# A change to a kernel

A Trainium2 kernel in raw Bass. Each change is traced through the code before it is run; then its result is given, and at the end why.

## The kernel

This version passes the check below. Parts that the changes do not touch are left out, as marked.

~~~python
import numpy as np
import concourse.bass as bass
from concourse import mybir
from contextlib import ExitStack
F32 = mybir.dt.float32
F32R = mybir.dt.float32r
I32 = mybir.dt.int32
ACT = mybir.ActivationFunctionType
ALU = mybir.AluOpType
AX = mybir.AxisListType
P = 128
BATCH, T, DM = 4, 1024, 256
N = 64
# ... lines 14 to 16 left out
TOK = BATCH * T
TILES = TOK // P
KEYS, HEADS, HD = 64, 16, 16
HID = 1024
BLK = 512
NBLK = TOK // BLK
TPB = BLK // P
EPS = 1e-5
DH = DM // P
HC = HID // P
# ... lines 27 to 29 left out
def mixer_program(nc, ctx, a, t):
    def sb(name, shape, dt=F32):
        return ctx.enter_context(nc.sbuf_tensor(name, shape, dt))
    def sem(name):
        return ctx.enter_context(nc.semaphore(name))
    V = sb("V", [P, DM, BC])
    Vf = V[:, :, :].rearrange("p d c -> p (d c)")
    V4 = V[:, :, :].rearrange("p d (b c) -> p d b c", b=BATCH)
    xres = sb("xres", [P, TILES, DM])
# ... lines 39 to 45 stand in the diff
    a64 = sb("a64", [N, DM])
    woT = sb("woT", [P, DH, DM])
# ... lines 48 to 54 left out
    ng = sb("ng", [P, 2, TILES])
    mhalf = sb("mhalf", [P, 2, 4])
    edit = sb("edit", [P, 2, DM])
# ... lines 58 to 66 stand in the diff
    EE = [ring[:, 1024 * (2 + k):1024 * (3 + k)] for k in range(2)]
    yT = [ring[:, 1024 * k:1024 * (k + 1)] for k in range(2)]
    zb = [ring[:, 1024 * (2 + k):1024 * (3 + k)] for k in range(2)]
    pair = t["pair"]
    coefT = pair[3][:, 0:512]
    alT = pair[3][:, 0:DM]
    wT = pair[3][:, 512:512 + P]
# ... lines 74 to 107 stand in the diff
        e.dma_start(EE[p][0:L, :], bass.AP(t["alS_h"], g * (GRP * N), [[0, L], [1, GRP * N]])).then_inc(A_in[p], 16)
# ... lines 109 to 144 stand in the diff
        e.wait_ge(kr_pad, 16)
        for g in range(2):
            al_load(e, g, g)
            tg_load(e, g, g)
        with e.Fori(1, NGRP // 2) as it:
            for p in range(2):
                e.wait_ge(h_ps, 4 * it + (2 * p - 2))
# ... lines 152 to 171 stand in the diff
        e.memset(rev[:, :], 0.0).then_inc(const, 1)
        e.memset(ones[:, :], 1.0).then_inc(const, 1)
        e.memset(mhalf[:, :], -0.5).then_inc(const, 1)
        e.iota(esc[:, :], [[0, 1]], base=-L, channel_multiplier=1, allow_small_or_imprecise_dtypes=True).then_inc(const, 1)
# ... lines 176 to 192 left out
        def gamma(g):
# ... lines 194 to 212 left out
        with e.Fori(0, NBLK // 2) as it:
            for p in range(2):
                e.wait_ge(zb_rdy, 8 * it + 4 * (p + 1))
                for j in range(4):
                    v = zb[p][:, j * DM:(j + 1) * DM]
# ... lines 218 to 240 stand in the diff
                tile = 4 * g + j
                e.wait_ge(zt_free, tile + 1)
                e.activation(zt[:, j, :].unsqueeze(1), xres[:, bass.ds(tile, 1), :], ACT.Identity,
                             bias=ng[:, 1, bass.ds(tile, 1)], scale=rs[:, 1, bass.ds(tile, 1)]).then_inc(z_rdy, 1)
# ... lines 245 to 248 left out
        for u in range(8):
# ... lines 250 to 252 left out
            e.activation(ksb[:, u % 4, :], kps[u % 2], ACT.Copy).then_inc(k_ev, 1)
            if u >= 1:
                row_store(u - 1)
# ... lines 256 to 268 stand in the diff
        def decays(p, turn):
            e.wait_ge(A_in[p], 16 * turn)
            e.activation(EE[p][0:L, :], EE[p][0:L, :], ACT.Exp, scale=esc[:, :]).then_inc(e_rdy, 1)
        def entries(g, p):
            e.activation(TG[p][N:P, :], Vf[N:P, bass.ds(g * (GRP * L), GRP * L)], ACT.Copy).then_inc(g_cp, 1)
# ... lines 274 to 305 left out
    def _(e):
# ... lines 307 to 361 left out
        for row, c in ((0, P), (N, 0)):
# ... lines 363 to 367 left out
        e.wait_ge(bc_in, 48)
# ... lines 369 to 374 left out
                to_chunks(2 * k + q, 3)
# ... lines 376 to 382 stand in the diff
            for j in range(4):
                to_chunks(g, j)
        e.wait_ge(zt_free, TILES + 4)
        for k in range(2):
            e.memset(dec[0:N, k, :].rearrange("p (b c) -> p b c", c=CH)[:, :, 0], 0.0).then_inc(dec0, 1)
        e.wait_ge(dec0, 2)
        e.memset(dec[N:P, 0, 0:1], 0.0).then_inc(x1_rdy, 1)
# ... lines 390 to 410 left out
    def _(e):
        e.wait_ge(const, 8)
        e.wait_ge(coef, 6)
# ... lines 414 to 436 stand in the diff
            if u >= 2:
                e.wait_ge(k_ev, u - 1)
            row = 0 if u < 4 else N
            for q in range(4):
# ... lines 441 to 453 stand in the diff
            e.wait_ge(*first_wait)
            for c in range(OCT):
                rhs = V4[:, bass.ds(o8 + c, 1), :, 0:CH - 1].rearrange("p a b c -> p (a b) c")
# ... lines 457 to 492 left out
        def project(i):
# ... lines 494 to 496 left out
            for j in range(TPB):
                for h in range(DH):
# ... lines 499 to 505 stand in the diff
            if i + 1 < NBLK:
                y_transposes(i + 1)
            project(i)
def attention_ffn_program(nc, ctx, a, t):
    def sb(name, shape, dt=F32):
        return ctx.enter_context(nc.sbuf_tensor(name, shape, dt))
    def sem(name):
        return ctx.enter_context(nc.semaphore(name))
# ... lines 514 to 521 stand in the diff
    prob = sb("prob", [P, 2, BLK])
# ... lines 523 to 529 stand in the diff
    mv = sb("mv2", [P, TPB, 2])
# ... lines 531 to 625 stand in the diff
        e.dma_start(bit_row, t["flag_col"].rearrange("p o -> o p")).then_inc(S["row_in"], 16)
        out_store(NBLK - 1)
        e.wait_ge(S["out_st"], 16 * NBLK)
    @block.gpsimd
    def _(e):
        e.memset(hmask[:, :], 1.0).then_inc(S["mk"], 1)
        e.memset(mh, -0.5).then_inc(S["mk"], 1)
        e.wait_ge(S["mk"], 2)
        for d in range(2):
            half = hmask[64 * d:64 * d + 64, :]
            e.affine_select(out=half, in_=half, compare_op=ALU.is_ge, fill=0.0, base=0, pattern=[[-HD, 4]], channel_multiplier=1).then_inc(S["mk"], 1)
        e.wait_ge(S["mk"], 4)
        for d in range(2):
            half = hmask[64 * d:64 * d + 64, :]
            e.affine_select(out=half, in_=half, compare_op=ALU.is_ge, fill=0.0, base=HD - 1, pattern=[[HD, 4]], channel_multiplier=-1).then_inc(S["mk"], 1)
        e.wait_ge(S["mk"], 6)
        def rstd(n):
            e.wait_ge(S["var_rdy"], n + 1)
            e.tensor_tensor(rs, ve, mh, ALU.pow).then_inc(S["rstd"], 1)
# ... lines 645 to 649 left out
        def keys(j):
            e.wait_ge(S["sc_ps"], 4 * j)
            for h in range(DH):
                src = keysT[:, bass.ds(j % NBLK // (T // BLK) * (DH * KEYS) + h * KEYS, KEYS)].unsqueeze(1).to_broadcast([P, 4, KEYS])
# ... lines 654 to 659 left out
                e.sem_inc(S["step_g2"], 1)
# ... lines 661 to 677 left out
        e.wait_ge(S["xbo_in"], 16)
        out_bias(0)
        keys(1)
        rstd(1)
        with e.Fori(0, NBLK - 1) as i:
            body(i, True)
# ... lines 684 to 701 stand in the diff
        def q_evac(j):
            e.wait_ge(S["nat_t"], 2 * j + 1)
            e.activation(qa[:, :, :].rearrange("p a t -> p (a t)"), pair[3][:, :], ACT.Copy).then_inc(S["t_ev"], 1)
# ... lines 705 to 732 left out
        def hidden(i, s):
            dst = h2 if s < HC else h1
# ... lines 735 to 738 left out
            e.activation(vb[:, s % 2, :], h_ps[s % 4], ACT.Gelu, scale=sc)
# ... lines 740 to 746 stand in the diff
            turns = 9 * i + 4
            table(ACT.Silu, turns)
            gated(i, attn)
# ... lines 750 to 752 left out
            for s in range(2 * HC):
# ... lines 754 to 760 left out
                if attn and s in VALUES_AT:
                    av_evac(j, VALUES_AT.index(s))
            out_evac(i, 0)
# ... lines 764 to 784 stand in the diff
        body(NBLK - 1, False)
    @block.vector
    def _(e):
        e.memset(bits[:, :], 0).then_inc(S["checked"], 1)
        e.memset(warm[:, :], 0.0).then_inc(S["vb0"], 1)
# ... lines 790 to 794 left out
            e.sem_inc(S["step_v2"], 1)
# ... lines 796 to 798 left out
            e.tensor_scalar_add(ve, mv[:, :, 1], EPS).then_inc(S["var_rdy"], 1)
# ... lines 800 to 803 left out
                e.tensor_scalar(nat[:, m, :], x1t[:, m * DM:(m + 1) * DM], mv[:, m, 0:1], rs[:, m:m + 1], ALU.subtract, ALU.mult).then_inc(S["nat_rdy"], 1)
# ... lines 805 to 825 left out
        def residual(j):
            e.wait_ge(S["wo_ps"], j + 1)
            e.wait_ge(S["x1b"], 4 * j + 4)
            e.tensor_tensor(x1t[:, :], pair[3][:, :], x1t[:, :], ALU.add).then_inc(S["x2_rdy"], 1)
# ... lines 830 to 833 left out
        def low(i, n, dst):
# ... lines 835 to 848 stand in the diff
                e.wait_ge(S["x1_in"], 16 * j)
                stats(2 * j)
            for m in range(HC):
                e.wait_ge(S["sg_rdy"], 8 * i + (m + 1))
                e.wait_ge(S["lo"], 24 * i + max(m - 1, 0))
                e.scalar_tensor_tensor(vb[:, m % 2, :], pair[m % 2][:, 512:1024], sc2[:, m:m + 1], sg[:, m % 2, :],
                                       ALU.mult, ALU.mult).then_inc(S["v_rdy"], 1)
# ... lines 856 to 864 left out
            for s in range(2 * HC):
# ... lines 866 to 870 left out
                if attn and s + 2 in TURN:
                    normalised(j, TURN.index(s + 2))
                if attn and s == 13:
                    residual(j)
# ... lines 875 to 891 stand in the diff
        stats(0)
# ... lines 893 to 903 left out
        with e.Fori(0, NBLK - 1) as i:
            body(i, True)
# ... lines 906 to 918 stand in the diff
                for m in range(TPB):
                    ins = e.transpose(pair[3][:, k * BLK + m * P:k * BLK + (m + 1) * P], nat[:, m, k * P:(k + 1) * P], ident[:, :])
            ins.then_inc(S["nat_t"], 1)
# ... lines 922 to 964 left out
        def gated(i, m):
# ... lines 966 to 968 left out
            elif m >= 2:
                e.wait_ge(S["v_rdy"], 8 * i + (m - 1))
            for g, w in enumerate((w1T, w2T)):
                for k in range(DH):
                    for part in range(2):
                        ins = e.matmul(pair[m % 2][:, 512 * g:512 * g + 512], w[:, k, m * P:(m + 1) * P], zT[part][:, k * BLK:(k + 1) * BLK],
# ... lines 975 to 980 stand in the diff
                    e.wait_ge(S["lo"], 24 * i + (HC * (s // HC) + k + 1))
                for part in range(2):
                    ins = e.matmul(bank, w[:, k, m * P:(m + 1) * P], src[part][:, k, :],
# ... lines 984 to 1002 left out
        def body(i, attn):
# ... lines 1004 to 1021 left out
            if attn:
# ... lines 1023 to 1048 stand in the diff
def exact_weights_program(nc, ctx, a, t):
    def sb(name, shape, dt=F32):
# ... lines 1051 to 1059 stand in the diff
    xt = sb("xtX", [P, TPB * DM])
    nat = sb("natX", [P, TPB, DM])
    sg = sb("sgX", [P, 2, BLK])
    st = sb("stX", [P, TPB, 6])
    mv = sb("mvX", [P, TPB, 2])
    lnv = sb("lnvX", [P, 3, TPB])
    ve, rs, mh = lnv[:, 0, :], lnv[:, 1, :], lnv[:, 2, :]
# ... lines 1067 to 1105 stand in the diff
        with e.If(needed(e)):
            e.memset(mh, -0.5).then_inc(half, 1)
            e.wait_ge(half, 1)
            with e.Fori(0, NBLK) as i:
                e.wait_ge(var_rdy, i + 1)
                e.tensor_tensor(rs, ve, mh, ALU.pow).then_inc(rstd, 1)
# ... lines 1112 to 1130 stand in the diff
                for m in range(HC):
                    e.wait_ge(mm, 26 * i + (m + 1))
                    e.wait_ge(gate_rdy, 8 * i + max(m - 1, 0))
                    e.activation(sg[:, m % 2, :], pair[m % 2][:, 0:512], ACT.Silu, scale=sc1[:, m:m + 1]).then_inc(sg_rdy, 1)
# ... lines 1135 to 1142 left out
    def _(e):
        with e.If(needed(e)):
            with e.Fori(0, NBLK) as i:
# ... lines 1146 to 1155 left out
                for m in range(TPB):
                    e.tensor_scalar(nat[:, m, :], xt[:, m * DM:(m + 1) * DM], mv[:, m, 0:1], rs[:, m:m + 1], ALU.subtract, ALU.mult).then_inc(nat_rdy, 1)
                for m in range(HC):
                    e.wait_ge(sg_rdy, 8 * i + (m + 1))
                    e.scalar_tensor_tensor(ha[:, m, :], pair[m % 2][:, 512:1024], sc2[:, m:m + 1], sg[:, m % 2, :], ALU.mult, ALU.mult).then_inc(gate_rdy, 1)
                e.wait_ge(o_t, i + 1)
                e.tensor_tensor(xt[:, :], pair[1][:, :], xt[:, :], ALU.add).then_inc(fin, 1)
# ... lines 1163 to 1185 stand in the diff
                return ins
            with e.Fori(0, NBLK) as i:
                e.wait_ge(nat_rdy, 4 * i + 4)
# ... lines 1189 to 1191 left out
                ins.then_inc(nat_t, 1)
# ... lines 1193 to 1203 left out
                for s in range(2 * HC):
# ... lines 1205 to 1210 left out
                    src = ha if s < HC else hb
                    product(turned["h1" if s < HC else "h2"], lambda k: src[:, k, :], s % HC, HC, h_ps[s % 4]).then_inc(mm, 1)
                for m in range(DH):
                    e.wait_ge(act_rdy, 16 * i + 2 * HC)
                    product(turned["w3"], lambda k: ha[:, k, :], m, HC, h_ps[m]).then_inc(mm, 1)
# ... lines 1216 to 1220 left out
def decoder_layer(nc, a):
# ... lines 1222 to 1240 stand in the diff
            with ExitStack() as one:
                mixer_program(nc, one, a, t)
            with ExitStack() as two:
# ... lines 1244 to 1264 stand in the diff
~~~

## The check

Each version is built for the chip and then run in the instruction-level simulator with its race detector on. The run must end, and the outputs must be finite and agree with the reference within bounds. A version can fail by a data race, a semaphore race, a deadlock, NaN or inf, wrong values, a read of memory that it has not written, or a refusal by the build. The simulator fills memory that was never written with NaN and refuses most reads of bytes that still belong to an earlier tile.

## Change 1, to the kernel above

~~~diff
--- before.py
+++ after.py
@@ -39,7 +39,6 @@
     ring = sb("ring", [P, 4096])
     dec = sb("dec", [P, 2, OCT * BC])
     zt = dec[:, :, :].rearrange("p a (b m) -> p (a b) m", b=2)
-    stage = sb("stage", [P, 2, 1024])
     gam = sb("gam", [P, DM])
     bet = sb("bet", [P, DM])
     bo = sb("bo", [P, DM])
@@ -58,9 +57,8 @@
     dtc = sb("dtc", [P, 4])
     pk = ring[:, 0:6 * P].rearrange("p (k d) -> p k d", k=6)
     ksb = ring[:, 0:2048].rearrange("p (a m) -> p a m", a=4)
-    natA = ring[:, 3072:3200].rearrange("p (h n) -> p h n", h=DH)
-    natB = ring[:, 3200:3328].rearrange("p (h n) -> p h n", h=DH)
-    natC = ring[:, 3328:3456].rearrange("p (h n) -> p h n", h=DH)
+    natABC = ring[:, 3072:3456].rearrange("p (v h n) -> p v h n", v=3, h=DH)
+    natA, natB, natC = natABC[:, 0], natABC[:, 1], natABC[:, 2]
     al3 = ring[:, 3456:3648].rearrange("p (u n) -> p u n", u=3)
     w10 = ring[:, 3712:3840].rearrange("p (u n) -> p u n", u=2)
     TG = [ring[:, 1024 * k:1024 * (k + 1)] for k in range(2)]
@@ -74,34 +72,24 @@
     hps = [pair[1][:, 512 * k:512 * (k + 1)] for k in range(2)]
     yps = [pair[2][:, 512 * k:512 * (k + 1)] for k in range(2)]
     kps = [pair[3][:, 512 * k:512 * (k + 1)] for k in range(2)]
-    wps = [pair[0], pair[2]]
     ident = t["ident"]
     kr, alS, x1d = t["kr"], t["alS"], t["x1d"]
-    ahead_w2 = [t[n][:, :, :].rearrange("p a (c k) -> p (a c) k", c=2) for n in ("vb", "sg")]
-    context = ahead_w2[0][0:KEYS]
-    coef_in, bc_in, x_in, d_in, scl_in = (sem(n) for n in ("coef_in", "bc_in", "x_in", "d_in", "scl_in"))
+    coef_in, bc_in, x_in, d_in = (sem(n) for n in ("coef_in", "bc_in", "x_in", "d_in"))
     const, exps, coef, al_st = sem("const"), sem("exps"), sem("coef"), sem("al_st")
     coef_t, pk_done, g_row, k_ps, k_ev, d_add = (sem(n) for n in ("coef_t", "pk_done", "g_row", "k_ps", "k_ev", "d_add"))
     kr_st = [sem(f"kr_st{k}") for k in range(4)]
     kr_pad = sem("kr_pad")
     nm_rdy, stat, aggr, var_rdy, powd, z_rdy, z_g, zt_free = (sem(n) for n in ("nm_rdy", "stat", "aggr", "var_rdy", "powd", "z_rdy", "z_g", "zt_free"))
-    w_in = [sem("w_in0"), sem("w_in1")]
-    w_t, w_ev = sem("w_t"), sem("w_ev")
+    w_in, wo_in = sem("w_in"), sem("wo_in")
     A_in, T_in = [sem("A_in0"), sem("A_in1")], [sem("T_in0"), sem("T_in1")]
     t_mask, e_rdy, g_cp, h_ps, h_scan, dec_rdy = (sem(n) for n in ("t_mask", "e_rdy", "g_cp", "h_ps", "h_scan", "dec_rdy"))
     y_ps, y_out, dec0, ezero = sem("y_ps"), sem("y_out"), sem("dec0"), sem("ezero")
     y_t, y_tev, pr_ps, zb_rdy, zb_b, x1a, x1_rdy = (sem(n) for n in ("y_t", "y_tev", "pr_ps", "zb_rdy", "zb_b", "x1a", "x1_rdy"))
     x1_st = [sem("x1_st0"), sem("x1_st1")]
     g_moved = sem("g_moved")
-    c_in, c_t, c_ev, ahead = sem("c_in"), sem("c_t"), sem("c_ev"), sem("ahead")
+    ahead = sem("ahead")
     step_v, step_t, step_g = (sem(n) for n in ("step_v", "step_t", "step_g"))
-    w1v = a["w1"].rearrange("(u c p) k -> u p c k", c=4, p=P)
-    h1v = a["h1"].rearrange("(u p) k -> u p k", p=P)
-    awv = a["aW"].rearrange("(c p) k -> p c k", p=P)
-    xv = a["x"].rearrange("b t d -> (b t) d").rearrange("(k j p) d -> k p j d", j=4, p=P)
-    x1v = x1d.rearrange("(k j p) d -> k p j d", j=4, p=P)
-    NW = 3 + HC
-    EARLY = 5
+    x1v = x1d
     def tg_load(e, g, p):
         e.dma_start(TG[p][0:L, :], bass.AP(t["kr_h"], g * (GRP * L), [[1, L], [1, GRP * L]])).then_inc(T_in[p], 16)
     def al_load(e, g, p):
@@ -109,36 +97,21 @@
     block = ctx.enter_context(nc.Block())
     @block.sync
     def _(e):
-        for v, dst in ((a["logA"], natA), (a["Bp"], natB), (a["Cp"], natC)):
-            e.dma_start(dst, v.rearrange("(h p) n -> p h n", p=P)).then_inc(coef_in, 16)
-        for h in range(DH):
-            e.dma_start(dtc[:, h:h + 1], a["log_dt"][h * P:(h + 1) * P].rearrange("(p o) -> p o", o=1)).then_inc(coef_in, 16)
-        for u in range(2):
-            e.dma_start(stage[:, u, :].rearrange("p (c k) -> p c k", c=4), w1v[u]).then_inc(w_in[u], 16)
-        e.dma_start(context, a["ctx"].rearrange("b s d -> s b d")).then_inc(c_in, 16)
+        e.dma_start(natABC, a["coef"]).then_inc(coef_in, 16)
+        e.dma_start(dtc[:, 0:2], a["log_dt"]).then_inc(coef_in, 16)
         for row, c in ((0, P), (N, 0)):
             e.dma_start(edit[row:row + 1, 0, c:c + P], a["Dp"][c:c + P].rearrange("(o d) -> o d", o=1)).then_inc(d_in, 16)
         for k in range(TILES // 4):
-            e.dma_start(xres[:, 4 * k:4 * k + 4, :], xv[k]).then_inc(x_in, 16)
+            e.dma_start(xres[:, 4 * k:4 * k + 4, :], a["x"][:, 4 * k:4 * k + 4, :]).then_inc(x_in, 16)
         e.wait_ge(coef, 4)
         e.dma_start(alS.rearrange("(h p) n -> p h n", p=P), al3[:, 0:DH, :]).then_inc(al_st, 16)
         for v, dst in ((a["gamma"], gam), (a["beta"], bet), (a["ab"], bo)):
             e.dma_start(dst[:, :], v.partition_broadcast(P)).then_inc(bc_in, 16)
-        e.wait_ge(w_t, 1)
-        e.dma_start(stage[:, 0, 0:512].rearrange("p (c k) -> p c k", c=2), awv).then_inc(w_in[0], 16)
+        e.dma_start(woT[:, :, :], a["aW"]).then_inc(wo_in, 16)
         e.wait_ge(d_add, 4)
         e.dma_start(V[N:P, P:DM, :], V[0:N, 0:P, :]).then_inc(g_moved, 16)
-        for v in range(2):
-            e.wait_ge(w_t, v + 2)
-            e.dma_start(stage[:, (1 + v) % 2, :], h1v[v]).then_inc(w_in[(1 + v) % 2], 16)
-        with e.Fori(0, HC // 2 - 1) as k:
-            for q in range(2):
-                e.wait_ge(w_t, 2 * k + (q + 4))
-                e.dma_start(stage[:, 1 - q, :], h1v[bass.ds(2 * k + (q + 2), 1)].rearrange("a p k -> (a p) k")).then_inc(w_in[1 - q], 16)
-        w2v = a["w2"].rearrange("(u c p) k -> u p c k", c=4, p=P)
-        e.wait_ge(c_t, 1)
-        for u in range(2):
-            e.dma_start(ahead_w2[u], w2v[u]).then_inc(ahead, 16)
+        for n in ("w1", "w2", "h1", "w3", "xW", "keys", "scl"):
+            e.dma_start(t[n], a[n]).then_inc(w_in, 16)
         e.wait_ge(al_st, 16)
         for s in kr_st:
             e.wait_ge(s, 32)
@@ -152,20 +125,17 @@
                 al_load(e, 2 * it + p, p)
                 e.wait_ge(y_ps, 4 * it + (2 * p - 2))
                 tg_load(e, 2 * it + p, p)
-        for v, c0, n in ((a["s1"], 0, HC), (a["s2"], HC, HC), (a["hs1"], 2 * HC, HC), (a["hs2"], 3 * HC, HC), (a["s3"], 4 * HC, DH)):
-            for c in range(n):
-                e.dma_start(t["scl"][:, c0 + c:c0 + c + 1], v[c * P:(c + 1) * P].rearrange("(p o) -> p o", o=1)).then_inc(scl_in, 16)
         e.wait_ge(x1_rdy, 2)
-        e.dma_start(t["x1t"][:, :].rearrange("p (j d) -> p j d", j=TPB), xres[:, 0:TPB, :]).then_inc(ahead, 16)
+        e.dma_start(t["x1t"][:, :], xres[:, 0:TPB, :].rearrange("p j d -> p (j d)")).then_inc(ahead, 16)
         with e.Fori(0, NBLK // 2) as it:
             for p in range(2):
                 e.wait_ge(x1_rdy, 2 * it + (p + 2))
-                e.dma_start(x1v[bass.ds(2 * it + p, 1)].rearrange("a p j d -> (a p) j d"),
-                            xres[:, bass.ds(8 * it + 4 * p, 4), :]).then_inc(x1_st[p], 16)
+                e.dma_start(x1v[bass.ds(2 * it + p, 1)].rearrange("a p m -> (a p) m"),
+                            xres[:, bass.ds(8 * it + 4 * p, 4), :].rearrange("p j d -> p (j d)")).then_inc(x1_st[p], 16)
         for s in x1_st:
             e.wait_ge(s, 16 * NBLK // 2)
-        e.wait_ge(ahead, 48)
-        e.wait_ge(scl_in, 16 * (4 * HC + DH))
+        e.wait_ge(ahead, 16)
+        e.wait_ge(w_in, 16 * 7)
     @block.gpsimd
     def _(e):
         e.memset(ident[:, :], 0.0).then_inc(const, 1)
@@ -218,23 +188,13 @@
                     e.tensor_tensor(v, v, bo[:, :], ALU.add).then_inc(zb_b, 1)
     @block.scalar
     def _(e):
-        e.wait_ge(coef_in, 80)
+        e.wait_ge(coef_in, 32)
         e.activation(dtc[:, 2:4], dtc[:, 0:2], ACT.Exp).then_inc(exps, 1)
         e.activation(natA, natA, ACT.Exp).then_inc(exps, 1)
         e.wait_ge(coef_t, 1)
         e.activation(a64[:, :], alT[0:N, :], ACT.Exp, scale=-float(L)).then_inc(pk_done, 1)
         for k in range(6):
             e.activation(pk[:, k, :], alT[:, P:DM], ACT.Exp, scale=-float(2 ** k)).then_inc(pk_done, 1)
-        def w_evac(u, dst, src):
-            e.wait_ge(w_t, u + 1)
-            e.activation(dst, src, ACT.Copy).then_inc(w_ev, 1)
-        for u in range(2):
-            w_evac(u, t["w1T"][:, :, 512 * u:512 * u + 512].rearrange("p k (c o) -> p c k o", c=4),
-                   wps[u][:, :].rearrange("p (c k o) -> p c k o", c=4, k=DH))
-        e.wait_ge(c_t, 1)
-        e.activation(t["keysT"][:, :], pair[1][:, 0:BATCH * DH * KEYS], ACT.Copy).then_inc(c_ev, 1)
-        def h1_evac(v, q):
-            w_evac(3 + v, t["h1T"][:, :, bass.ds(P * v, P)], wps[1 - q][:, :].rearrange("p (k o) -> p k o", k=HC))
         def norm_apply(g):
             e.wait_ge(nm_rdy, g + 1)
             for j in range(4):
@@ -256,13 +216,9 @@
             if u in (3, 6):
                 norm_apply(u // 6)
         row_store(7)
-        w_evac(2, woT[:, :, :].rearrange("p k (c o) -> p c k o", c=2), wps[0][:, 0:512].rearrange("p (c k o) -> p c k o", c=2, k=DH))
-        for v in range(EARLY - 3):
-            h1_evac(v, v % 2)
         with e.Fori(0, HC // 2 - 1) as k:
             for q in range(2):
                 norm_apply(2 * k + (q + 2))
-                h1_evac(2 * k + (q + 2), q)
         e.wait_ge(const, 8)
         e.wait_ge(g_moved, 16)
         e.wait_ge(g_row, 8)
@@ -376,7 +332,6 @@
         shifts(7, 1)
         e.wait_ge(k_ps, 8)
         e.tensor_copy(V[N:N + 1, :, L - 1], edit[N:N + 1, 1, :]).then_inc(g_row, 1)
-        e.wait_ge(c_ev, 1)
         for k in range(2):
             e.memset(hps[k][0:N, :], 0.0).then_inc(h_scan, 1)
         for g in (6, 7):
@@ -414,23 +369,6 @@
         for h in range(DH):
             e.transpose(alT[:, h * P:(h + 1) * P], al3[:, h:h + 2, :].rearrange("p u n -> p (u n)"), ident[:, :])
         e.transpose(wT, w10[:, :, :].rearrange("p u n -> p (u n)"), ident[:, :]).then_inc(coef_t, 1)
-        def w_transposes(u, ps, srcs):
-            for n, src in enumerate(srcs):
-                ins = e.transpose(ps[:, n * P:(n + 1) * P], src, ident[:, :])
-            ins.then_inc(w_t, 1)
-        def early_unit(u):
-            e.wait_ge(w_in[u % 2], 16 * (u // 2 + 1))
-            if u >= 2:
-                e.wait_ge(w_ev, u - 1)
-            w_transposes(u, wps[u % 2], [stage[:, u % 2, n * P:(n + 1) * P] for n in range(4 if u == 2 else 8)])
-        for u in range(2):
-            early_unit(u)
-        e.wait_ge(c_in, 16)
-        for b in range(BATCH):
-            for h in range(DH):
-                c = (DH * b + h) * KEYS
-                ins = e.transpose(pair[1][:, c:c + KEYS], context[:, b, h * P:(h + 1) * P], ident[0:KEYS, 0:KEYS])
-        ins.then_inc(c_t, 1)
         e.wait_ge(g_row, 7)
         e.wait_ge(d_add, 4)
         for u in range(8):
@@ -441,13 +379,6 @@
                 c = u % 4 * 32 + q * 8
                 ins = e.matmul(kps[u % 2][32 * q:32 * q + 32, :], ones[row:row + N, 0:32], Vf[row:row + N, c * L:(c + 8) * L], start=True, stop=True)
             ins.then_inc(k_ps, 1)
-        for u in range(2, EARLY):
-            early_unit(u)
-        with e.Fori(0, HC // 2 - 1) as k:
-            for q in range(2):
-                e.wait_ge(w_in[1 - q], 16 * k + 16 * (3 + q))
-                e.wait_ge(w_ev, 2 * k + (q + 4))
-                w_transposes(0, wps[1 - q], [stage[:, 1 - q, n * P:(n + 1) * P] for n in range(8)])
         e.wait_ge(zt_free, TILES + 4)
         e.wait_ge(ezero, 2)
         def states(o8, q, first_wait):
@@ -499,7 +430,7 @@
                     ins = e.matmul(pair[2 + i % 2][:, j * DM:(j + 1) * DM], yT[i % 2][:, h * BLK + j * P:h * BLK + (j + 1) * P],
                                    woT[:, h, :], start=(h == 0), stop=(h == DH - 1))
             ins.then_inc(pr_ps, 1)
-        e.wait_ge(w_ev, NW)
+        e.wait_ge(wo_in, 16)
         e.wait_ge(y_out, DM // OCT)
         y_transposes(0)
         for i in range(NBLK):
@@ -514,8 +445,6 @@
     h1 = [sb("h1hi", [P, HC, BLK], F32R), sb("h1lo", [P, HC, BLK], F32R)]
     h2 = [sb("h2hi", [P, HC, BLK], F32R), sb("h2lo", [P, HC, BLK], F32R)]
     zT = [sb("zThi", [P, DH * BLK], F32R), sb("zTlo", [P, DH * BLK], F32R)]
-    w2T = sb("w2T", [P, DH, HID], F32R)
-    w3T = sb("w3T", [P, HC, DM], F32R)
     xr = sb("xr", [P, TPB * DM])
     nat = sb("nat", [P, TPB, DM])
     qa = sb("qa", [P, DH, BLK])
@@ -523,7 +452,6 @@
     pT = sb("pT", [P, 4, BLK])
     kblk = sb("kblk", [P, BLK])
     vblk = sb("vblk", [P, DM])
-    xwoT = sb("xwoT", [P, DH, DM])
     xbo = sb("xbo", [P, DM])
     hmask = sb("hmask", [P, 4])
     st = sb("st2", [P, TPB, 6])
@@ -531,95 +459,65 @@
     lnv = sb("lnv", [P, 3, TPB])
     ve, rs, mh = lnv[:, 0, :], lnv[:, 1, :], lnv[:, 2, :]
     red = sb("red", [P, 3, 2, 8])
-    bits = sb("bits", [P, P], I32)
+    bits = sb("bits", [P, BLK], I32)
     most = sb("most", [P, 1], I32)
     warm = sb("warm", [P, 2])
-    bit_row = bits[0:1, :]
+    bit_row = sb("bit_row", [1, P], I32)[:, :]
     pair, ident, scl = t["pair"], t["ident"], t["scl"]
     x1d, x2d = t["x1d"], t["x2d"]
-    w1T, h1T = t["w1T"], t["h1T"]
-    keysT, x1t, vb, sg = (t[n] for n in ("keysT", "x1t", "vb", "sg"))
-    h2T = sb("h2T", [P, HC, HID], F32R)
-    stage = [vb[:, :, :].rearrange("p a t -> p (a t)"), sg[:, :, :].rearrange("p a t -> p (a t)")]
+    w1T, w2T, w3T, h1T, h2T, xwoT = (t[n] for n in ("w1T", "w2T", "w3T", "h1T", "h2T", "xW"))
+    keysT, x1t, vb, sg = (t[n] for n in ("keys", "x1t", "vb", "sg"))
     t_ps = [pair[3][:, 512 * k:512 * (k + 1)] for k in range(2)]
     h_ps = [pair[k // 2][:, 512 * (k % 2):512 * (k % 2) + 512] for k in range(4)]
     sc1, sc2, sch, sc3 = scl[:, 0:8], scl[:, 8:16], (scl[:, 16:24], scl[:, 24:32]), scl[:, 32:34]
-    w_in = [sem("pw_in0"), sem("pw_in1")]
-    names = ("pw_t", "pw_ev", "xbo_in", "mk", "k_rdy", "v_rdy2", "vb0",
+    names = ("h2_in", "xbo_in", "mk", "k_rdy", "v_rdy2", "vb0",
              "stat2", "aggr2", "var_rdy", "rstd", "nat_rdy", "nat_t", "x1b", "sc_ps", "mx", "sub", "exped", "summed", "rcp", "p_rdy",
              "p_t", "t_ev", "av", "wo_ps", "x2a", "x2_rdy", "z_hi", "z_lo", "mm", "sg_rdy", "v_rdy", "hi", "lo", "o_ev", "o_t", "fin1", "fin",
-             "x1_in", "v_in", "xr_in", "x2_st", "out_st", "step_v2", "step_s2", "raw_in", "checked", "folded", "col_st", "row_in", "flagged", "warm", "step_g2")
+             "x1_in", "v_in", "xr_in", "x2_st", "out_st", "step_v2", "step_s2", "checked", "folded", "col_st", "row_in", "flagged", "warm", "step_g2")
     S = {n: sem(n) for n in names}
     def blk_rows(d, i):
-        return d.rearrange("(k j p) d -> k p j d", j=TPB, p=P)[bass.ds(i, 1)].rearrange("a p j d -> (a p) j d")
-    w3v = a["w3"].rearrange("(u p) k -> u p k", p=P)
-    h2v = a["h2"].rearrange("(u p) k -> u p k", p=P)
-    xwv = a["xW"].rearrange("(c p) k -> p c k", p=P)
-    NW = 5 + HC
-    UNITS_AT = [2, 4, 6, 8, 10]
-    raw_wide = [a[n].rearrange("(i p) k -> i p k", p=P) for n in ("h1", "h2")]
-    raw_narrow = [a["w1"].rearrange("(i p) k -> i p k", p=P), a["w2"].rearrange("(i p) k -> i p k", p=P),
-                  a["w3"].rearrange("(i r) (q k) -> i (r q) k", i=NBLK, q=4)]
-    sg_flat = sg[:, :, :].rearrange("p a t -> p (a t)")
-    CHECK = [10, 11, 12]
+        return d[bass.ds(i, 1)].rearrange("a p m -> (a p) m")
+    CHECK, LAST_CHECK, FLAG_AT = [10, 11, 12], [1, 2, 3], 10
     TURN = [2, 5, 8, 11]
     SCORES_AT = [1, 3, 6]
     VALUES_AT = [6, 12]
     block = ctx.enter_context(nc.Block())
     @block.sync
     def _(e):
-        def unit_load(u):
-            dst = stage[u % 2]
-            e.wait_ge(S["pw_t"], u - 1)
-            if u == 2:
-                e.dma_start(dst[:, 0:512].rearrange("p (c k) -> p c k", c=2), xwv).then_inc(w_in[u % 2], 16)
-            else:
-                e.dma_start(dst, w3v[u - 3] if u < 5 else h2v[u - 5]).then_inc(w_in[u % 2], 16)
         def attn_loads(j):
             if not (isinstance(j, int) and j == 0):
                 e.wait_ge(S["x2_st"], 16 * j)
                 e.sem_inc(S["step_s2"], 1)
                 e.wait_ge(S["nat_rdy"], 8 * j)
-                e.dma_start(x1t[:, :].rearrange("p (j d) -> p j d", j=TPB), blk_rows(x1d, j)).then_inc(S["x1_in"], 16)
+                e.dma_start(x1t[:, :], blk_rows(x1d, j)).then_inc(S["x1_in"], 16)
             e.wait_ge(S["av"], 2 * j)
             seq = j // (T // BLK)
             for d in range(2):
                 e.dma_start(vblk[KEYS * d:KEYS * (d + 1), :], a["ctx"][bass.ds(seq, 1)].rearrange("a s d -> (a s) d")).then_inc(S["v_in"], 16)
         def x2_store(j):
             e.wait_ge(S["x2_rdy"], j + 1)
-            e.dma_start(blk_rows(x2d, j), x1t[:, :].rearrange("p (j d) -> p j d", j=TPB)).then_inc(S["x2_st"], 16)
+            e.dma_start(blk_rows(x2d, j), x1t[:, :]).then_inc(S["x2_st"], 16)
         def res_load(i):
             e.wait_ge(S["x2_st"], 16 * i + 16)
             e.wait_ge(S["out_st"], 16 * i)
-            e.dma_start(xr[:, :].rearrange("p (j d) -> p j d", j=TPB), blk_rows(x2d, i)).then_inc(S["xr_in"], 16)
-        def raw_loads(i):
-            for k, src in enumerate(raw_wide):
-                e.wait_ge(*((S["v_rdy"], 8 * i + 8) if k == 0 else (S["checked"], 12 * i + 5)))
-                e.dma_start(sg_flat, src[bass.ds(i, 1)].rearrange("a p k -> (a p) k")).then_inc(S["raw_in"], 16)
-            e.wait_ge(S["checked"], 12 * i + 9)
-            for k, src in enumerate(raw_narrow):
-                e.dma_start(sg_flat[:, k * DM:(k + 1) * DM], src[bass.ds(i, 1)].rearrange("a p k -> (a p) k")).then_inc(S["raw_in"], 16)
+            e.dma_start(xr[:, :], blk_rows(x2d, i)).then_inc(S["xr_in"], 16)
         def out_store(i):
             e.wait_ge(S["fin"], i + 1)
-            e.dma_start(blk_rows(a["out"].rearrange("b t d -> (b t) d"), i), xr[:, :].rearrange("p (j d) -> p j d", j=TPB)).then_inc(S["out_st"], 16)
+            e.dma_start(blk_rows(a["out"], i), xr[:, :]).then_inc(S["out_st"], 16)
         attn_loads(0)
         e.dma_start(xbo[:, :], a["xb"].partition_broadcast(P)).then_inc(S["xbo_in"], 16)
-        for u in range(2, NW):
-            unit_load(u)
+        e.dma_start(t["h2"], a["h2"]).then_inc(S["h2_in"], 16)
         x2_store(0)
         attn_loads(1)
         with e.Fori(0, NBLK - 2) as i:
             res_load(i)
-            raw_loads(i)
             x2_store(i + 1)
             attn_loads(i + 2)
             out_store(i)
         res_load(NBLK - 2)
-        raw_loads(NBLK - 2)
         x2_store(NBLK - 1)
         out_store(NBLK - 2)
         res_load(NBLK - 1)
-        raw_loads(NBLK - 1)
         e.wait_ge(S["folded"], 2)
         e.dma_start(t["flag_col"], most[:, :]).then_inc(S["col_st"], 16)
         e.wait_ge(S["col_st"], 16)
@@ -684,18 +582,6 @@
         body(NBLK - 1, False)
     @block.scalar
     def _(e):
-        def w_evac(u, dst, src):
-            e.wait_ge(S["pw_t"], u + 1)
-            e.activation(dst, src, ACT.Copy).then_inc(S["pw_ev"], 1)
-        def unit_evac(u):
-            src = pair[u % 2][:, :]
-            if u < 2:
-                w_evac(u, w2T[:, :, 512 * u:512 * u + 512].rearrange("p k (c o) -> p c k o", c=4), src.rearrange("p (c k o) -> p c k o", c=4, k=DH))
-            elif u > 2:
-                dst = w3T[:, :, P * (u - 3):P * (u - 2)] if u < 5 else h2T[:, :, P * (u - 5):P * (u - 4)]
-                w_evac(u, dst, src.rearrange("p (k o) -> p k o", k=HC))
-            else:
-                w_evac(u, xwoT[:, :, :].rearrange("p k (c o) -> p c k o", c=2), src[:, 0:512].rearrange("p (c k o) -> p c k o", c=2, k=DH))
         def table(function, n):
             e.wait_ge(S["warm"], n)
             e.activation(warm[:, 1:2], warm[:, 0:1], function).then_inc(S["warm"], 1)
@@ -740,7 +626,6 @@
             e.activation(dst[0][:, m, :], h_ps[s % 4], ACT.Gelu, scale=sc).then_inc(S["hi"], 1)
         def out_evac(i, m):
             e.wait_ge(S["mm"], 26 * i + (25 + m))
-            e.wait_ge(S["checked"], 12 * i + 13)
             e.activation(sg[:, m, :], h_ps[m], ACT.Copy, scale=sc3[:, m:m + 1]).then_inc(S["o_ev"], 1)
         def body(i, attn):
             j = i + 1
@@ -764,21 +649,14 @@
             if attn:
                 z_evac(j)
             out_evac(i, 1)
-        for u in range(UNITS_AT[0]):
-            unit_evac(u)
         q_evac(0)
         e.wait_ge(S["vb0"], 1)
         for u in range(4):
             exp(0, u, u)
-            unit_evac(UNITS_AT[u])
             if u == 2:
                 av_evac(0, 0)
-            for w in range(UNITS_AT[u] + 1, UNITS_AT[u + 1]):
-                unit_evac(w)
             turn_evac(0, u)
         av_evac(0, 1)
-        for w in range(UNITS_AT[4], NW):
-            unit_evac(w)
         z_evac(0)
         with e.Fori(0, NBLK - 1) as i:
             body(i, True)
@@ -835,14 +713,22 @@
             e.wait_ge(S["hi"], 24 * i + (n + 1))
             e.tensor_tensor(dst[1][:, n % HC, :], vb[:, n % 2, :], dst[0][:, n % HC, :], ALU.subtract).then_inc(S["lo"], 1)
         def checked(i, k):
-            e.wait_ge(S["raw_in"], 80 * i + (16, 32, 80)[k])
-            raw = sg_flat.bitcast(I32)
-            folds = ((0, 512, 512), (0, 256, 256), (0, P, P)) if k < 2 else ((0, DM, DM), (0, 2 * DM, DM), (0, P, P))
-            for n, (to, other, width) in enumerate(folds):
-                e.wait_ge(S["checked"], 12 * i + (4 * k + n + 1))
-                e.tensor_tensor(raw[:, to:to + width], raw[:, to:to + width], raw[:, other:other + width], ALU.bitwise_or).then_inc(S["checked"], 1)
-            e.wait_ge(S["checked"], 12 * i + (4 * k + 4))
-            e.tensor_tensor(bits[:, :], bits[:, :], raw[:, 0:P], ALU.bitwise_or).then_inc(S["checked"], 1)
+            if k < 2:
+                row = t[("h1", "h2")[k]][:, bass.ds(i, 1), :].rearrange("p a o -> p (a o)").bitcast(I32)
+                parts = [(row[:, h * BLK:(h + 1) * BLK], BLK) for h in range(2)]
+            else:
+                w1, w2, w3 = (t[n].rearrange("p a o -> p (a o)").bitcast(I32) for n in ("w1", "w2", "w3"))
+                parts = [(w[:, bass.ds(DM * i, DM)], DM) for w in (w1, w2, w3)]
+            if k == 1:
+                e.wait_ge(S["h2_in"], 16)
+            for n, (part, width) in enumerate(parts):
+                e.wait_ge(S["checked"], 7 * i + (2 * k + n + 1))
+                e.tensor_tensor(bits[:, 0:width], bits[:, 0:width], part, ALU.bitwise_or).then_inc(S["checked"], 1)
+        def folded():
+            e.wait_ge(S["checked"], 7 * NBLK + 1)
+            e.tensor_scalar(bits[:, :], bits[:, :], 0xFFF, None, ALU.bitwise_and).then_inc(S["folded"], 1)
+            e.wait_ge(S["folded"], 1)
+            e.tensor_reduce(most[:, :], bits[:, :], AX.X, ALU.max).then_inc(S["folded"], 1)
         def body(i, attn):
             j = i + 1
             if attn:
@@ -875,17 +761,16 @@
                     stats(2 * j + 1)
                 if attn and s == 14:
                     normed(2 * j + 1)
-                if s in CHECK:
-                    checked(i, CHECK.index(s))
+                checks = CHECK if attn else LAST_CHECK
+                if s in checks:
+                    checked(i, checks.index(s))
+                if not attn and s == LAST_CHECK[2] + 1:
+                    folded()
+                if not attn and s == FLAG_AT:
+                    e.wait_ge(S["row_in"], 16)
+                    e.tensor_reduce(t["flag"][:, :], bit_row, AX.X, ALU.max).then_inc(S["flagged"], 1)
             if attn:
                 z_lo(j)
-            else:
-                e.wait_ge(S["checked"], 12 * NBLK + 1)
-                e.tensor_scalar(bits[:, :], bits[:, :], 0xFFF, None, ALU.bitwise_and).then_inc(S["folded"], 1)
-                e.wait_ge(S["folded"], 1)
-                e.tensor_reduce(most[:, :], bits[:, :], AX.X, ALU.max).then_inc(S["folded"], 1)
-                e.wait_ge(S["row_in"], 16)
-                e.tensor_reduce(t["flag"][:, :], bit_row, AX.X, ALU.max).then_inc(S["flagged"], 1)
             e.wait_ge(S["o_t"], i + 1)
             e.wait_ge(S["xr_in"], 16 * i + 16)
             e.tensor_tensor(xr[:, :], pair[2][:, :], xr[:, :], ALU.add).then_inc(S["fin"], 1)
@@ -906,13 +791,6 @@
         body(NBLK - 1, False)
     @block.tensor
     def _(e):
-        def unit_turn(u):
-            if u >= 2:
-                e.wait_ge(w_in[u % 2], 16 * (u // 2))
-                e.wait_ge(S["pw_ev"], u - 1)
-            for n in range(HC if u != 2 else 4):
-                ins = e.transpose(pair[u % 2][:, n * P:(n + 1) * P], stage[u % 2][:, n * P:(n + 1) * P], ident[:, :])
-            ins.then_inc(S["pw_t"], 1)
         def turn_nat(n):
             e.wait_ge(S["nat_rdy"], 4 * n + 4)
             for k in range(DH):
@@ -975,6 +853,8 @@
                                        start=(k == 0 and part == 0), stop=(k == DH - 1 and part == 1))
             ins.then_inc(S["mm"], 1)
         def product(i, s, w, src, bank):
+            if s == HC:
+                e.wait_ge(S["h2_in"], 16)
             m = s % HC
             for k in range(HC):
                 if m == 0:
@@ -1023,26 +903,17 @@
                 turn_z(j)
             last(i, 1)
             turn_out(i)
-        for u in range(UNITS_AT[0]):
-            unit_turn(u)
         turn_q(0)
         scores(0, 0)
         for u in range(4):
-            unit_turn(UNITS_AT[u])
             if u == 2:
                 values(0, 0)
             if u < 3:
                 scores(0, u + 1)
-            for w in range(UNITS_AT[u] + 1, UNITS_AT[u + 1]):
-                unit_turn(w)
             turn_p(0, u)
         values(0, 1)
-        e.wait_ge(S["pw_ev"], 3)
         project(0)
-        for w in range(UNITS_AT[4], NW):
-            unit_turn(w)
         turn_z(0)
-        e.wait_ge(S["pw_ev"], NW)
         with e.Fori(0, NBLK - 1) as i:
             body(i, True)
         body(NBLK - 1, False)
@@ -1051,9 +922,7 @@
         return ctx.enter_context(nc.sbuf_tensor(name, shape, dt))
     def sem(name):
         return ctx.enter_context(nc.semaphore(name))
-    turned = {"w1": sb("w1X", [P, DH, HID]), "w2": sb("w2X", [P, DH, HID]), "w3": sb("w3X", [P, HC, DM]),
-              "h1": sb("h1X", [P, HC, HID]), "h2": sb("h2X", [P, HC, HID])}
-    stage = [sb("stageX0", [P, 1024]), sb("stageX1", [P, 1024])]
+    turned = {n: t[n] for n in ("w1", "w2", "w3", "h1", "h2")}
     ha = sb("haX", [P, HC, BLK])
     hb = sb("hbX", [P, HC, BLK])
     zT = sb("zTX", [P, DH * BLK])
@@ -1067,39 +936,23 @@
     pair, ident, scl = t["pair"], t["ident"], t["scl"]
     h_ps = [pair[k // 2][:, 512 * (k % 2):512 * (k % 2) + 512] for k in range(4)]
     sc1, sc2, sch, sc3 = scl[:, 0:8], scl[:, 8:16], (scl[:, 16:24], scl[:, 24:32]), scl[:, 32:34]
-    w_in = [sem("xw_in0"), sem("xw_in1")]
-    w_t, w_ev, x_in, half, stat, aggr, var_rdy, rstd, nat_rdy, nat_t, z_rdy = (sem("x" + n) for n in (
-        "w_t", "w_ev", "x_in", "half", "stat", "aggr", "var_rdy", "rstd", "nat_rdy", "nat_t", "z_rdy"))
+    x_in, half, stat, aggr, var_rdy, rstd, nat_rdy, nat_t, z_rdy = (sem("x" + n) for n in (
+        "x_in", "half", "stat", "aggr", "var_rdy", "rstd", "nat_rdy", "nat_t", "z_rdy"))
     mm, sg_rdy, gate_rdy, act_rdy, o_ev, o_t, fin, out_st, step_v, step_t = (sem("x" + n) for n in (
         "mm", "sg_rdy", "gate_rdy", "act_rdy", "o_ev", "o_t", "fin", "out_st", "step_v", "step_t"))
     def rows(d, i):
-        return d.rearrange("(k j p) d -> k p j d", j=TPB, p=P)[bass.ds(i, 1)].rearrange("a p j d -> (a p) j d")
-    xt3 = xt[:, :].rearrange("p (j d) -> p j d", j=TPB)
-    natural = {n: a[n].rearrange("(u c p) k -> u p c k", c=4, p=P) for n in ("w1", "w2")}
-    natural.update({n: a[n].rearrange("(u p) k -> u p k", p=P) for n in ("w3", "h1", "h2")})
-    NARROW, WIDE = (("w1", 0), ("w2", 2), ("w3", 4)), (("h1", 6), ("h2", 6 + HC))
+        return d[bass.ds(i, 1)].rearrange("a p m -> (a p) m")
     block = ctx.enter_context(nc.Block())
     def needed(e):
         return e.value_load(t["flag"][0:1, 0:1], min_val=0, max_val=0xFFF) > 0
     @block.sync
     def _(e):
         with e.If(needed(e)):
-            for n, base in NARROW:
-                for u in range(2):
-                    if base > 0:
-                        e.wait_ge(w_t, base + u - 1)
-                    dst = stage[u][:, :].rearrange("p (c k) -> p c k", c=4) if n != "w3" else stage[u][:, :]
-                    e.dma_start(dst, natural[n][u]).then_inc(w_in[u], 16)
-            for n, base in WIDE:
-                with e.Fori(0, HC // 2) as k:
-                    for q in range(2):
-                        e.wait_ge(w_t, 2 * k + (base + q - 1))
-                        e.dma_start(stage[q][:, :], natural[n][bass.ds(2 * k + q, 1)].rearrange("a p k -> (a p) k")).then_inc(w_in[q], 16)
             with e.Fori(0, NBLK) as i:
                 e.wait_ge(out_st, 16 * i)
-                e.dma_start(xt3, rows(t["x2d"], i)).then_inc(x_in, 16)
+                e.dma_start(xt[:, :], rows(t["x2d"], i)).then_inc(x_in, 16)
                 e.wait_ge(fin, i + 1)
-                e.dma_start(rows(a["out"].rearrange("b t d -> (b t) d"), i), xt3).then_inc(out_st, 16)
+                e.dma_start(rows(a["out"], i), xt[:, :]).then_inc(out_st, 16)
             e.wait_ge(out_st, 16 * NBLK)
     @block.gpsimd
     def _(e):
@@ -1112,19 +965,6 @@
     @block.scalar
     def _(e):
         with e.If(needed(e)):
-            for n, base in NARROW:
-                for u in range(2):
-                    e.wait_ge(w_t, base + u + 1)
-                    if n == "w3":
-                        e.activation(turned[n][:, :, P * u:P * (u + 1)], pair[u][:, :].rearrange("p (k o) -> p k o", k=HC), ACT.Copy).then_inc(w_ev, 1)
-                    else:
-                        e.activation(turned[n][:, :, 512 * u:512 * u + 512].rearrange("p k (c o) -> p c k o", c=4),
-                                     pair[u][:, :].rearrange("p (c k o) -> p c k o", c=4, k=DH), ACT.Copy).then_inc(w_ev, 1)
-            for n, base in WIDE:
-                with e.Fori(0, HC // 2) as k:
-                    for q in range(2):
-                        e.wait_ge(w_t, 2 * k + (base + q + 1))
-                        e.activation(turned[n][:, :, bass.ds(2 * P * k + P * q, P)], pair[q][:, :].rearrange("p (k o) -> p k o", k=HC), ACT.Copy).then_inc(w_ev, 1)
             with e.Fori(0, NBLK) as i:
                 e.wait_ge(nat_t, i + 1)
                 e.activation(zT[:, :], pair[3][:, :], ACT.Copy).then_inc(z_rdy, 1)
@@ -1163,23 +1003,6 @@
     @block.tensor
     def _(e):
         with e.If(needed(e)):
-            for n, base in NARROW:
-                for u in range(2):
-                    e.wait_ge(w_in[u], 8 * base + 16)
-                    if base > 0:
-                        e.wait_ge(w_ev, base + u - 1)
-                    for c in range(HC):
-                        ins = e.transpose(pair[u][:, c * P:(c + 1) * P], stage[u][:, c * P:(c + 1) * P], ident[:, :])
-                    ins.then_inc(w_t, 1)
-            for n, base in WIDE:
-                with e.Fori(0, HC // 2) as k:
-                    for q in range(2):
-                        e.wait_ge(w_in[q], 16 * k + (8 * base + 16))
-                        e.wait_ge(w_ev, 2 * k + (base + q - 1))
-                        for c in range(HC):
-                            ins = e.transpose(pair[q][:, c * P:(c + 1) * P], stage[q][:, c * P:(c + 1) * P], ident[:, :])
-                        ins.then_inc(w_t, 1)
-            e.wait_ge(w_ev, 6 + 2 * HC)
             def product(w, src, m, chunks, bank):
                 for k in range(chunks):
                     ins = e.matmul(bank, w[:, k, m * P:(m + 1) * P], src(k), start=(k == 0), stop=(k == chunks - 1))
@@ -1222,19 +1045,26 @@
     with ExitStack() as ctx:
         t = {}
         t["ident"] = ctx.enter_context(nc.sbuf_tensor("ident", [P, P], F32))
-        t["scl"] = ctx.enter_context(nc.sbuf_tensor("scl", [P, 4 * HC + DH], F32))
         t["pair"] = [ctx.enter_context(nc.psum_tensor(f"pair{k}", [P, 1024], F32)) for k in range(4)]
         t["flag"] = ctx.enter_context(nc.sbuf_tensor("flag", [1, 1], I32))
         kr_h = nc.dram_tensor("kernel_rows", [1, DM * L + L], F32, kind="Internal")
         al_h = nc.dram_tensor("alpha_rows", [DM, N], F32, kind="Internal")
         t["kr_h"], t["kr"], t["alS_h"], t["alS"] = kr_h, kr_h.ap(), al_h, al_h.ap()
         t["flag_col"] = nc.dram_tensor("flag_column", [P, 1], I32, kind="Internal").ap()
-        t["x1d"] = nc.dram_tensor("x1_rows", [TOK, DM], F32, kind="Internal").ap()
-        t["x2d"] = nc.dram_tensor("x2_rows", [TOK, DM], F32, kind="Internal").ap()
+        t["x1d"] = nc.dram_tensor("x1_rows", [NBLK, P, TPB * DM], F32, kind="Internal").ap()
+        t["x2d"] = nc.dram_tensor("x2_rows", [NBLK, P, TPB * DM], F32, kind="Internal").ap()
+        for n, shape in (("scl", [P, 4 * HC + DH]), ("xW", [P, DH, DM]), ("keys", [P, BATCH * DH * KEYS])):
+            h = ctx.enter_context(nc.sbuf_tensor(n, shape, F32))
+            t[n] = h[tuple(slice(None) for _ in shape)]
+        for n, shape in (("w1", [P, DH, HID]), ("w2", [P, DH, HID]), ("w3", [P, HC, DM]), ("h1", [P, HC, HID]), ("h2", [P, HC, HID])):
+            if n == "h2":
+                at = nc.sbuf_top - 4 * HC * HID
+            else:
+                at = nc.sbuf_base
+                ctx.enter_context(nc.sbuf_tensor(n + "_room", shape, F32))
+            t[n] = nc.alloc_sbuf_tensor_at(n + "_flat", shape, F32, offset=at)[:, :, :]
+            t[n + "T"] = nc.alloc_sbuf_tensor_at(n + "_turned", shape, F32R, offset=at)
         with ExitStack() as shared:
-            t["w1T"] = shared.enter_context(nc.sbuf_tensor("w1T", [P, DH, HID], F32R))
-            t["h1T"] = shared.enter_context(nc.sbuf_tensor("h1T", [P, HC, HID], F32R))
-            t["keysT"] = shared.enter_context(nc.sbuf_tensor("keysT", [P, BATCH * DH * KEYS], F32))
             t["x1t"] = shared.enter_context(nc.sbuf_tensor("x1t", [P, TPB * DM], F32))
             t["vb"] = shared.enter_context(nc.sbuf_tensor("vbuf", [P, 2, BLK], F32))
             t["sg"] = shared.enter_context(nc.sbuf_tensor("sg", [P, 2, BLK], F32))
@@ -1244,21 +1074,38 @@
                 attention_ffn_program(nc, two, a, t)
         with ExitStack() as three:
             exact_weights_program(nc, three, a, t)
-_NAMES = {"x": "x", "ctx_1024": "ctx", "L0_attn_log_A": "logA", "L0_attn_B_param": "Bp", "L0_attn_C_param": "Cp",
-          "L0_attn_D_param": "Dp", "L0_attn_log_dt": "log_dt", "L0_attn_ln_gamma": "gamma", "L0_attn_ln_beta": "beta",
-          "L0_attn_W_out": "aW", "L0_attn_b_out": "ab", "L0_xattn_W_out": "xW", "L0_xattn_b_out": "xb",
-          "L0_ffn_w1_w": "w1", "L0_ffn_w1_s": "s1", "L0_ffn_w2_w": "w2", "L0_ffn_w2_s": "s2", "L0_ffn_h1_w": "h1",
-          "L0_ffn_h1_s": "hs1", "L0_ffn_h2_w": "h2", "L0_ffn_h2_s": "hs2", "L0_ffn_w3_w": "w3", "L0_ffn_w3_s": "s3"}
+def turned(w, parts):
+    w = np.asarray(w)
+    return w.T.reshape(parts, P, w.shape[0]).transpose(1, 0, 2)
+def columns(v):
+    v = np.asarray(v)
+    return v.reshape(-1, P).T
+def layouts(x, ctx_1024, L0_attn_log_A, L0_attn_B_param, L0_attn_C_param, L0_attn_D_param, L0_attn_log_dt, L0_attn_ln_gamma,
+            L0_attn_ln_beta, L0_attn_W_out, L0_attn_b_out, L0_xattn_W_out, L0_xattn_b_out, L0_ffn_w1_w, L0_ffn_w1_s, L0_ffn_w2_w,
+            L0_ffn_w2_s, L0_ffn_h1_w, L0_ffn_h1_s, L0_ffn_h2_w, L0_ffn_h2_s, L0_ffn_w3_w, L0_ffn_w3_s):
+    out = {}
+    out["x"] = np.asarray(x).reshape(TILES, P, DM).transpose(1, 0, 2)
+    out["ctx"] = np.asarray(ctx_1024)
+    out["keys"] = np.asarray(ctx_1024).reshape(BATCH, KEYS, DH, P).transpose(3, 0, 2, 1).reshape(P, BATCH * DH * KEYS)
+    out["coef"] = np.stack([np.asarray(v).reshape(DH, P, N) for v in (L0_attn_log_A, L0_attn_B_param, L0_attn_C_param)]).transpose(2, 0, 1, 3)
+    out["log_dt"] = columns(L0_attn_log_dt)
+    out["Dp"], out["gamma"], out["beta"] = L0_attn_D_param, L0_attn_ln_gamma, L0_attn_ln_beta
+    out["ab"], out["xb"] = L0_attn_b_out, L0_xattn_b_out
+    out["aW"], out["xW"] = turned(L0_attn_W_out, DH), turned(L0_xattn_W_out, DH)
+    out["w1"], out["w2"], out["w3"] = turned(L0_ffn_w1_w, DH), turned(L0_ffn_w2_w, DH), turned(L0_ffn_w3_w, HC)
+    out["h1"], out["h2"] = turned(L0_ffn_h1_w, HC), turned(L0_ffn_h2_w, HC)
+    out["scl"] = np.concatenate([columns(v) for v in (L0_ffn_w1_s, L0_ffn_w2_s, L0_ffn_h1_s, L0_ffn_h2_s, L0_ffn_w3_s)], axis=1)
+    return {n: np.ascontiguousarray(v) for n, v in out.items()}
 def kernel(**inputs):
     import concourse.bacc as _bacc
     from concourse.bass_utils import run_bass_kernel_spmd as _run
     nc = _bacc.Bacc("TRN2", target_bir_lowering=False, num_devices=1)
     arrays, aps = {}, {}
-    for name, short in _NAMES.items():
-        v = np.ascontiguousarray(inputs[name])
-        arrays[f"in_{short}"] = v
-        aps[short] = nc.dram_tensor(f"in_{short}", v.shape, mybir.dt.from_np(v.dtype), kind="ExternalInput").ap()
-    aps["out"] = nc.dram_tensor("out", (BATCH, T, DM), F32, kind="ExternalOutput").ap()
+    for name, v in layouts(**inputs).items():
+        arrays[f"in_{name}"] = v
+        aps[name] = nc.dram_tensor(f"in_{name}", v.shape, mybir.dt.from_np(v.dtype), kind="ExternalInput").ap()
+    aps["out"] = nc.dram_tensor("out", (NBLK, P, TPB * DM), F32, kind="ExternalOutput").ap()
     decoder_layer(nc, aps)
     r = _run(nc, [arrays], core_ids=[0])
-    return r.results[0]["out"]
+    out = r.results[0]["out"].reshape(NBLK, P, TPB, DM).transpose(0, 2, 1, 3)
+    return np.ascontiguousarray(out).reshape(BATCH, T, DM)
~~~

### Trace

1. Hunks in order.
- Mixer buffers: `stage` goes, and natA/B/C become views of one `natABC` (ring 3072:3456).
- Mixer semaphores: `w_t`, `w_ev`, the `w_in` pair, `c_*` and `scl_in` go. One `w_in` and `wo_in` come.
- Mixer sync: prearranged loads of coef, log_dt, x, aW and seven resident tensors, plus flat x1 stores.
- Mixer scalar, vector and tensor: the weight and context transposes and evacuations go, with their waits.
- Attention/FFN: w2T, w3T, xwoT and h2T come from `t`, `bits` grows to [P, 512], `bit_row` gets its own tensor, and `h2_in` is new. The raw reloads go, `checked` reads the resident weights, and the final fold moves into the s loop.
- Exact program: the weight phase goes, and it reads `t[n]`.
- Decoder: resident allocations, some through `alloc_sbuf_tensor_at`, each with an F32 and an F32R name on one offset. Host: `layouts` and the output unpacking.

2. Do the coefficient layouts match? Stacking (3,2,128,64) and transposing (2,0,1,3) gives (128,3,2,64). `natABC` has 384 columns, viewed as v=3, h=2, n=64. `columns(log_dt)` is [128,2] with [p,h]=v[h*128+p], as the old per-h loads gave. The two DMAs give 32, and scalar now waits `coef_in` 32, which only both full counts reach. The match is exact.

3. x, x1, x2 and out: host x is [p,tile,d], and slice 4k:4k+4 is the old `(k j p) d` view. The x1 store for block 2it+p takes xres tiles 8it+4p to +3, flattened (j d). Both x1d and x2d are [8,128,1024], and every visible reader uses `blk_rows` or `rows` of the same form. Output [k,p,j,d] is transposed (0,2,1,3) to k,j,p,d and reshaped to 4096 tokens. Token order is preserved.

4. Weights: `turned(w)` gives [p,k,o]=w[o,k*128+p]. For w1 (1024x256) that is [128,2,1024], for w3 [128,8,256] and for h1 [128,8,1024], which are the layouts that `w[:, k, m*P:(m+1)*P]` expects. Keys: transpose (3,0,2,1) gives column (2b+h)*64+key, equal to the old `c = (DH * b + h) * KEYS`. Scales: 8+8+8+8+2=34 columns, in the order s1, s2, hs1, hs2, s3 that `sc1`, `sc2`, `sch` and `sc3` slice.

5. Who writes the resident bytes before they are read? The mixer sync loads w1, w2, h1, w3, xW, keys and scl, seven DMAs, and ends with `e.wait_ge(w_in, 16 * 7)`. All seven sharing one semaphore is safe, since only the full total is awaited. woT has its own `wo_in` 16, awaited before `y_transposes(0)` and hence before `project`. h2 is absent from the mixer list. It is loaded in the second program, with two kinds of reader: PE at s=8, which has `if s == HC: e.wait_ge(S["h2_in"], 16)`, and `checked` k=1, which waits too. PE products s=9..15 follow in PE order.

6. Does h2's fixed place at `sbuf_top - 32768` overlap anything in the second program? In bytes, the low residents are ident 512, flag 4, scl 136, xW 2048, keys 2048, w1, w2 and w3 24576, and h1 32768, together 62092. The shared x1t, vb and sg add 12288, giving 74380. Program two has h1/h2 pairs 65536, zT pair 8192, xr, nat, qa and prob 16384, pT 8192, kblk, vblk and xbo 4096, bits 2048, bit_row 512, and small tensors 16+96+32+48+192+4+8=396. That is 105356, for an end at 179736. The Trainium skill's SBUF page gives about 208 KiB usable after the descriptor scratch: 212992-32768=180224. Slack is 488 bytes. Rounding small tensors up to 32 adds 136, which still leaves 352 for any constants of the builder. Tight, but disjoint on these figures.

7. The mixer may extend over h2's place: N=64, V 65536, xres 32768, ring 16384 and dec 4096 (L=64, BC=64, OCT=8 as the printed shapes imply). With gam, bet, bo, a64, woT and edit the sum is about 126976, ending near 201356 before the few unseen small tensors. That does cross 180224. Is it harmful? h2 is written only in the second block, after the mixer's block has closed, where the second program's own tensors already reuse mixer memory. The third program needs 62092 plus roughly 50 KiB, well below h2.

8. Mixer waits that left with the transposes: `c_ev` protected the context evacuation's read of pair[1] from vector's hps memsets, and that evacuation no longer exists. `w_ev` NW before project also put scalar's kps reads (pair[3]) before project(1)'s write. Does another edge remain? The row stores follow `k_ev`, sync waits every `kr_st` and `kr_pad` before `tg_load`, and y_out depends on T_in, so `y_out` 32 covers it. The wps banks pair[0] and pair[2] have no mixer weight user left. alT reads against the k matmuls never passed through `w_ev`: the first two transposes waited only `w_in`.

9. The `checked` count: memset gives 1. Block i adds 2+2+3=7. Waits at i=0 are 1,2 / 3,4 / 5,6,7. At i=4: 29..35. At i=7: 50..56, and fold waits 57, met by 1+56. Slices: h1 row i for 8 rows, and 256*i for 2048-column w1, w2 and w3, so i=7 ends at 2048. Bitwise or on int32 is exact in raw-bit mode. Both inputs start at partition 0, same quadrant.

10. Does the last block hang? Checks run at s=1,2,3, fold at s=4. Sync reaches `folded` 2 after out_store(6), which needs fin 7 from body 6, and res_load(7), which needs x2_st 128 and out_st 112. It then stores the column, waits `col_st`, and loads the row. Vector waits `row_in` at s=10. Nothing sync needs before it comes from later than s=4. `bit_row` no longer aliases bits.

11. `out_evac` loses its `checked` wait. Does the write of sg race vector's gate reads? It waits mm 26i+25, a product after `lo` values that vector issues after its gate reads, so the order holds. turn_out's sg reads precede the next block's gated matmuls in PE order, whose `mm` Silu needs. The raw DMA users of sg are gone.

12. Prologue of program two: unit turns used pair[0], pair[1] and vb/sg stages, and all of these uses vanish together. `pw_ev` 3 guarded xwoT and is replaced by step 5. Other prologue waits inside scores, values and project are left out; the steady-state body calls the same helpers without unit turns.

13. F32R names read bytes that a DMA wrote as F32, with no rounding copy. Values whose low 12 bits are zero need none. Others raise the flag, and the exact program recomputes all blocks from the F32 names. Whether the builder objects to such an alias, or to bitcast after a dynamic slice, cannot be seen; the Trainium skill does not say. The exact program's removed waits guarded only its own loading, and its weights were complete when earlier blocks ended.

14. No fault follows from the printed lines. The riskiest new access is the h2 load at the top of SBUF, closed by the small gap that step 6 leaves and by `h2_in` before both readers. Residual risk is a builder objection to the F32/F32R alias, or the gap being smaller than computed. The forecast is a pass.

Verdict before the run: it passes the check (chance of passing: 80 in 100).

### Result

The version read memory that it had not written, or went out of bounds.

~~~text
RuntimeError: Attempt to read data for sbuf tensor w1_turned_50 (id: 13) accessed memory that's potentially conflicting with
  - w1_flat_49 (line 1065, 
~~~

## Why change 1 failed

Another version passed the same check. Against the failing version (the hunks that bear on the fault; 2 others are left out):

~~~diff
--- before.py
+++ after.py
@@ -110,7 +110,12 @@
         e.dma_start(woT[:, :, :], a["aW"]).then_inc(wo_in, 16)
         e.wait_ge(d_add, 4)
         e.dma_start(V[N:P, P:DM, :], V[0:N, 0:P, :]).then_inc(g_moved, 16)
-        for n in ("w1", "w2", "h1", "w3", "xW", "keys", "scl"):
+        for n in ("w1", "w2", "h1", "w3", "h2"):
+            e.dma_start(t["d" + n], a[n]).then_inc(w_d, 16)
+        e.wait_ge(w_d, 80)
+        for n in ("w1", "w2", "h1", "w3"):
+            e.dma_start(t[n].bitcast(F32), t["d" + n]).then_inc(w_in, 16)
+        for n in ("xW", "keys", "scl"):
             e.dma_start(t[n], a[n]).then_inc(w_in, 16)
         e.wait_ge(al_st, 16)
         for s in kr_st:
@@ -506,7 +511,7 @@
             e.dma_start(blk_rows(a["out"], i), xr[:, :]).then_inc(S["out_st"], 16)
         attn_loads(0)
         e.dma_start(xbo[:, :], a["xb"].partition_broadcast(P)).then_inc(S["xbo_in"], 16)
-        e.dma_start(t["h2"], a["h2"]).then_inc(S["h2_in"], 16)
+        e.dma_start(t["h2"].bitcast(F32), t["dh2"]).then_inc(S["h2_in"], 16)
         x2_store(0)
         attn_loads(1)
         with e.Fori(0, NBLK - 2) as i:
@@ -922,7 +927,7 @@
         return ctx.enter_context(nc.sbuf_tensor(name, shape, dt))
     def sem(name):
         return ctx.enter_context(nc.semaphore(name))
-    turned = {n: t[n] for n in ("w1", "w2", "w3", "h1", "h2")}
+    turned = {n: t[n].bitcast(F32) for n in ("w1", "w2", "w3", "h1", "h2")}
     ha = sb("haX", [P, HC, BLK])
     hb = sb("hbX", [P, HC, BLK])
     zT = sb("zTX", [P, DH * BLK])
@@ -1058,12 +1063,11 @@
             t[n] = h[tuple(slice(None) for _ in shape)]
         for n, shape in (("w1", [P, DH, HID]), ("w2", [P, DH, HID]), ("w3", [P, HC, DM]), ("h1", [P, HC, HID]), ("h2", [P, HC, HID])):
             if n == "h2":
-                at = nc.sbuf_top - 4 * HC * HID
+                t[n + "T"] = nc.alloc_sbuf_tensor_at(n + "_turned", shape, F32R, offset=nc.sbuf_top - 4 * HC * HID)
             else:
-                at = nc.sbuf_base
-                ctx.enter_context(nc.sbuf_tensor(n + "_room", shape, F32))
-            t[n] = nc.alloc_sbuf_tensor_at(n + "_flat", shape, F32, offset=at)[:, :, :]
-            t[n + "T"] = nc.alloc_sbuf_tensor_at(n + "_turned", shape, F32R, offset=at)
+                t[n + "T"] = ctx.enter_context(nc.sbuf_tensor(n + "_turned", shape, F32R))
+            t[n] = t[n + "T"][:, :, :]
+            t["d" + n] = nc.dram_tensor("d_" + n, shape, F32, kind="Internal").ap()
         with ExitStack() as shared:
             t["x1t"] = shared.enter_context(nc.sbuf_tensor("x1t", [P, TPB * DM], F32))
             t["vb"] = shared.enter_context(nc.sbuf_tensor("vbuf", [P, 2, BLK], F32))
~~~

The fault is two tensor names on the same SBUF bytes. `t[n] = nc.alloc_sbuf_tensor_at(n + "_flat", shape, F32, offset=at)` and `n + "_turned"` with F32R share one `at`, for w1 over the `_room` tensor. The mixer sync queue writes w1 through the flat name: `e.dma_start(t[n], a[n])`. The FFN matmuls of `gated` take w1 through `w1T`, the turned name. The message names w1_turned as the tensor read and w1_flat as the conflict. The matmul as reader is likely; the message does not name the instruction.

The deciding rule is in the stated check: most reads are refused where the bytes still belong to an earlier tile. The message shows that it goes by tensor, not by address alone.

The repair allocates only `_turned`, makes `t[n]` a view of it, and writes or reads it as F32 through `.bitcast(F32)` in the mixer loads, the h2 load and `turned`. That removes the second owner. Nothing printed shows that the message needed the DRAM bounce through `"d" + n` .

On a chip both names are one address with the same 4-byte words. The loads are awaited by `w_in` 112 and `h2_in` 16. By the code only the checker objects; not run on a chip.

The trace in hindsight. Step 13 had the right place and left it: "Whether the builder objects to such an alias ... cannot be seen". It asked only about the builder. The check also names the simulator, which refuses most reads of bytes that still belong to an earlier tile, and that text was printed. Step 5 asked who writes the resident bytes but followed addresses: w1 is written as `w1_flat` and read as `w1_turned`, so under the name read nobody writes it. Setting the loop's two `alloc_sbuf_tensor_at` calls beside `w1T, w2T, w3T, h1T, h2T, xwoT = ...` would have shown this before the run.

Step 14 then ranked the h2 load at the top of SBUF as the riskiest access, kept the alias only as a residual risk of a builder objection, and wrongly concluded that no fault follows from the printed lines. The sums recount correctly (62092, 74380, 179736), and the passing version keeps h2 at the same top offset, so that place was sound. The former kernel had no such alias: `w1T` was one F32R tensor, filled by an activation under its own name.

To carry over. When a change places two tensors at one offset to get a second dtype, check for each read that the bytes were written under the tensor being read; the simulator tracks owners by tensor, and a bitcast view of one tensor passed here.
